# A change to a kernel

A Trainium2 kernel in raw Bass. Each change is traced through the code before it is run; then its result is given, and at the end why.

## The inputs

From the reference program:

~~~python
kernel_name = 'mk_seq_postln_d1_jaxref_r4_6f3937'
_drawn_inputs = setup_inputs
def setup_inputs(seed: int=0):
    np.random.seed(seed)
    _w = jnp.asarray
    def _L0_attn_setup():
        import jax, jax.numpy as jnp
        import numpy as np
        D_MODEL = 256
        N_HEADS = 16
        D_HIDDEN = 1024
        BATCH = 2
        N_CTX = 512
        def _split_heads(t, n_heads):
            B, S, D = t.shape
            return t.reshape(B, S, n_heads, D // n_heads).transpose(0, 2, 1, 3)
        key = jax.random.key(seed)
        ks = jax.random.split(key, 4)
        scale = 0.02
        x = jax.random.normal(ks[0], (BATCH, N_CTX, D_MODEL), dtype=jnp.float32)
        Wk = jax.random.normal(ks[1], (D_MODEL, D_MODEL), dtype=jnp.float32) * scale
        bk = jnp.zeros((D_MODEL,), dtype=jnp.float32)
        Wv = jax.random.normal(ks[2], (D_MODEL, D_HIDDEN), dtype=jnp.float32) * scale
        bv = jnp.zeros((D_HIDDEN,), dtype=jnp.float32)
        Wf = jax.random.normal(ks[3], (D_HIDDEN, D_MODEL), dtype=jnp.float32) * scale
        bf = jnp.zeros((D_MODEL,), dtype=jnp.float32)
        return {'x': x, 'Wk': Wk, 'bk': bk, 'Wv': Wv, 'bv': bv, 'Wf': Wf, 'bf': bf}
    _L0_attn_in = _L0_attn_setup()
    def _L0_ffn_setup():
        import jax, jax.numpy as jnp
        import numpy as np
        DIM = 256
        HIDDEN = 768
        SCALE = 1.0 / 127.0
        def _dequant(w_int, dtype):
            return w_int.astype(dtype) * jnp.asarray(SCALE, dtype)
        key = jax.random.key(seed)
        k_x, k_g, k_u, k_d = jax.random.split(key, 4)
        x = jax.random.normal(k_x, (4, 512, DIM), dtype=jnp.float32)
        w_gate = jax.random.randint(k_g, (HIDDEN, DIM), -127, 128, dtype=jnp.int32)
        w_up = jax.random.randint(k_u, (HIDDEN, DIM), -127, 128, dtype=jnp.int32)
        w_down = jax.random.randint(k_d, (DIM, HIDDEN), -127, 128, dtype=jnp.int32)
        return {'x': x, 'w_gate': w_gate, 'w_up': w_up, 'w_down': w_down}
    _L0_ffn_in = _L0_ffn_setup()
    _d = {'L0_attn_x': _L0_attn_in['x'], 'L0_attn_Wk': _L0_attn_in['Wk'], 'L0_attn_bk': _L0_attn_in['bk'], 'L0_attn_Wv': _L0_attn_in['Wv'], 'L0_attn_bv': _L0_attn_in['bv'], 'L0_attn_Wf': _L0_attn_in['Wf'], 'L0_attn_bf': _L0_attn_in['bf'], 'L0_ffn_w_gate': _L0_ffn_in['w_gate'], 'L0_ffn_w_up': _L0_ffn_in['w_up'], 'L0_ffn_w_down': _L0_ffn_in['w_down']}
    _x0 = _d['L0_attn_x']
    _d['L0_attn_x'] = jax.random.normal(jax.random.fold_in(jax.random.key(seed), 1), (8, 1024, 256), dtype=_x0.dtype)
    del _x0
    return _d
def setup_inputs(seed=0):
    import zlib
    import numpy as np
    out = dict(_drawn_inputs(seed))
    spreads = {'L0_attn_bk': (0.0, 0.8), 'L0_attn_bv': (0.0, 0.372), 'L0_attn_bf': (0.0, 0.1)}
    factors = {'L0_attn_Wk': 5.078, 'L0_attn_Wv': 4.415}
    for name, (base, spread) in spreads.items():
        noise = np.random.default_rng([zlib.crc32(name.encode()), seed]).standard_normal(out[name].shape)
        drawn = base * np.exp(spread * noise) if base else spread * noise
        out[name] = jnp.asarray(drawn.astype(out[name].dtype))
    for name, factor in factors.items():
        out[name] = (out[name] * factor).astype(out[name].dtype)
    return out
~~~

## The kernel

This version passes the check below. Parts that the changes do not touch are left out, as marked.

~~~python
from contextlib import ExitStack
import concourse.bass as bass
from concourse import mybir
F32 = mybir.dt.float32
F32R = mybir.dt.float32r
BF16 = mybir.dt.bfloat16
F16 = mybir.dt.float16
I32 = mybir.dt.int32
ALU = mybir.AluOpType
ACT = mybir.ActivationFunctionType
AX = mybir.AxisListType
P = 128
BANK = 512
MASKED = -1.0e30
EPS = 1.0e-5
HSCALE = 0.125
SQ = 32
LN_EXP = "natural_log_exp_and_others"
QSCALE = 1.0 / 127.0
HSTEP = 64
SROWS = 48
SHROWS = 2
GT = tuple((0, u) for u in range(4)) + tuple((1, u) for u in range(8))
GS = ((0, 0), (4, 0), (5, 0), (2, 0), (6, 0), (7, 0), (1, 0), (4, 1), (5, 1), (3, 0), (6, 1), (7, 1))
NS = 12
NBURST = 8
RINGP = 3
LEAD = 2
PV_AT = (2, 2, 3, 4, 4, 5, 5, 6, 7, 8, 8, 9)
O0_AT = 5
O1_AT = 10
DEN_AT = 11
DEN_COPY_AT = 12
ALONE = 2
JOB_AT = (6, 7, 9)
YSCALE = 2048.0
def walk(eng, steps, first, unroll, rounds, body):
    for r in range(first):
        body(r, 0)
    with eng.Fori(0, rounds) as it:
        for k in range(unroll):
            body(first + k, it)
    for r in range(first + unroll * rounds, steps):
        body(r, 0)
def settle(eng, passed):
    eng.sem_inc(passed, 1)
def after(r, b, lag):
    return divmod(NBURST * r + b - lag, NBURST)
def build(nc, xT, x, Wk, bk, Wv, bv, Wf, bf, wg, wu, wd, out):
    B, D, S = xT.shape
    HV = Wv.shape[1]
    FH = wg.shape[1]
    DH = 16
    H = D // DH
    DV = HV // H
    DC = D // P
    HC = HV // P
    FC = FH // P
    NT = S // P
    PAIRS = B * H // 2
    U = BANK
    UT = U // P
    UNITS = B * S // U
    HPC = P // DH
    assert DH * 8 == P and DV * 2 == P and S == 2 * U and 3 * DH == SROWS and UT == 4
    qd = nc.dram_tensor("q_rows", (3, B, H, DH, S), F32, kind="Internal").ap()
    kd = nc.dram_tensor("k_rows", (3, B, H, DH, S), F32, kind="Internal").ap()
    vd = nc.dram_tensor("v_pairs", (PAIRS, NT, P, P), F32, kind="Internal").ap()
    od = nc.dram_tensor("o_heads", (B, HV, S), F32, kind="Internal").ap()
    sd = nc.dram_tensor("shifts", (PAIRS, 2, SHROWS, S), F32, kind="Internal").ap()
    dd = nc.dram_tensor("denominators", (PAIRS, 2, 2, BANK), F32, kind="Internal").ap()
    rd = nc.dram_tensor("reciprocals", (B, H, S), F32, kind="Internal").ap()
    with ExitStack() as ctx:
        def sb(name, shape, dt, c=ctx):
            return c.enter_context(nc.sbuf_tensor(name, shape, dt))
        def sem(name):
            return ctx.enter_context(nc.semaphore(name))
# ... lines 78 to 103 left out
        RING = 4
        qctx = ExitStack()
        Q = [sb(f"q_stack{i}", [HSTEP + SROWS + SHROWS, S], F32R, qctx) for i in range(RING)]
        qctx.close()
        dn = [dn0, sb("den_wide1", [P, HC, U], F32)]
        K = [sb(f"k_stack{i}", [HSTEP + SROWS + SHROWS, S], F32R) for i in range(RING)]
        V = [sb(f"v_pair{i}", [P, NT, P], F32) for i in range(RING)]
# ... lines 111 to 115 left out
        den_r = sb("den_reciprocal", [P, 8 * S // P], F32)
# ... lines 117 to 122 left out
        def q0_of(t):
            c, u = GT[t]
            return max(BANK * c, P * u)
        def width_of(t):
            return BANK * (GT[t][0] + 1) - q0_of(t)
        W = [sb(f"weights{t}", [P, 2, width_of(t)], F32, abctx) for t in range(NS)]
# ... lines 129 to 150 left out
        rg = [ctx.enter_context(nc.psum_tensor(f"ring{i}", [P, 2, BANK], F32)) for i in range(RINGP)]
        oo = [ctx.enter_context(nc.psum_tensor(f"o_acc{i}", [P, BANK], F32)) for i in range(2)]
# ... lines 153 to 162 left out
        s_wrest = sem("ffn_weights_ready")
        s_passed = {e: sem(f"passed_{e}") for e in ("sp", "act", "pool", "dve")}
# ... lines 165 to 182 left out
        s_st = sem("scoresT_ready")
        s_w = sem("weights_made")
# ... lines 185 to 190 left out
        s_dst = [sem(f"den_stored{i}") for i in range(2)]
        s_dcl = sem("den_compact_loaded")
        s_rec = sem("reciprocals_ready")
        s_rst = sem("reciprocals_stored")
        s_oev = sem("o_copied")
        s_ost = [sem(f"o_stored{i}") for i in range(2)]
# ... lines 197 to 223 left out
        JOBS = [("k", c, 0) for c in range(DC)] + [("v", i, hf) for i in range(UT) for hf in range(2)]
        NB = len(a_banks)
        NJ = len(JOBS)
        NV = NJ - DC
        SHARE = (range(0, 3), range(3, 5), range(5, 8), range(8, 10))
        GROUPS = PAIRS // 4
        def unit_beside(r, it):
            a = r // 4 + ALONE
            return a + it if a < UNITS else None
        def job_at(r, it, b):
            for back in range(2):
                if r - back >= 0 and b + NBURST * back in JOB_AT and unit_beside(r - back, it) is not None:
                    share = SHARE[(r - back) % 4]
                    i = JOB_AT.index(b + NBURST * back) - len(JOB_AT) + len(share)
                    if i >= 0:
                        return share[i], unit_beside(r - back, it)
            return None
        def job_ended(r, it, b):
            return job_at(r, it, b - 1) if b else job_at(r - 1, it, NBURST - 1)
        def bank_of(what, i):
            return rg[(2 * i + (what == "s")) % RINGP]
        def uses(b):
            return [("s" if p % 2 else "t", p // 2) for p in range(RINGP * b, RINGP * (b + 1))]
        def wait_job_copied(eng, a, j):
            if j < DC:
                eng.wait_ge(s_ks, DC * a + j + 1)
            else:
                eng.wait_ge(s_ev, NV * a + j - DC + 1)
        def is_diag(t):
            c, u = GT[t]
            return u >= 4 * c
        def masked(t):
            return sum(is_diag(i) for i in range(t + 1))
        NM = masked(NS - 1)
        ADDS = (1, 2, 3, 7, 8, 9, 10, 11)
        NA = len(ADDS)
        def added(t):
            return sum(i <= t for i in ADDS)
        STEPS_B = PAIRS + 5
        LOOP_B = (STEPS_B, 12, 4, UNITS - ALONE - 4)
        STEPS_C = UNITS + 1
        LOOP_C = (STEPS_C, 3, 2, (UNITS - 6) // 2)
        def unit_of(r, it):
            return r // 2 + it, (r % 2) * U
        @block.sync
        def _(sp):
            def load_x(a, first=False):
                if not first:
                    sp.wait_ge(s_xs, a)
                    settle(sp, s_passed["sp"])
                sp.dma_start(xt[:], xT[bass.ds(a // 2, 1), :, bass.ds(a % 2 * U, U)].rearrange(
                    "o (c p) t -> (o p) c t", p=P)).then_inc(s_xt, 16)
            def store_rows(rows, parts, stored, a):
                for m, split in enumerate(parts):
                    sp.dma_start(rows.rearrange("m b h d t -> m b (h d) t")[m, bass.ds(a // 2, 1), :,
                                                                           bass.ds(a % 2 * U, U)].rearrange(
                        "o (c p) t -> (o p) c t", p=P), split[:].bitcast(F32)).then_inc(stored, 16)
            def store_q(a):
                sp.wait_ge(s_xs, a + 1)
                settle(sp, s_passed["sp"])
                store_rows(qd, (x_hi, x_hi, x_lo), s_qst, a)
            def store_k(a):
                sp.wait_ge(s_ks, DC * (a + 1))
                settle(sp, s_passed["sp"])
                store_rows(kd, (k_hi, k_lo, k_hi), s_kst, a)
            def store_v(a, i):
                sp.wait_ge(s_ev, NV * a + 2 * (i + 1))
                settle(sp, s_passed["sp"])
                sp.dma_start(vd[bass.ds(a // 2 * HC, HC), bass.ds(a % 2 * UT + i, 1)].rearrange(
                    "h o t v -> (o t) h v"), vs[:, i].rearrange("t (h v) -> t h v", v=P)
                    ).then_inc(s_vst[i], 16)
            def load_stacks(r, it):
                n = r + RING * it
                slot = r % RING
                if r % 4 == 0:
                    for stored in (s_qst, s_kst):
                        sp.wait_ge(stored, 16 * 3 * (min(r // 4 + 2, UNITS) + it))
                        settle(sp, s_passed["sp"])
                if r >= RING:
                    sp.wait_ge(s_st, NS * (n - RING + 1))
                    settle(sp, s_passed["sp"])
                for stack, rows in ((Q, qd), (K, kd)):
                    for h in range(2):
                        sp.dma_start(stack[slot][HSTEP * h:HSTEP * h + SROWS, :].bitcast(F32),
                                     rows.rearrange("m b h d t -> m (b h) d t")[:, bass.ds(2 * n + h, 1)].rearrange(
                                         "m o d t -> (o d) m t")).then_inc(s_stack[slot], 16)
            def load_v(r, it):
                n = r + RING * it
                slot = r % RING
                if r % 4 == 0:
                    for stored in s_vst:
                        sp.wait_ge(stored, 16 * (min(r // 4 + 2, UNITS) + it))
                        settle(sp, s_passed["sp"])
                if r >= RING:
                    sp.wait_ge(s_pv, NS * (n - RING + 1))
                    settle(sp, s_passed["sp"])
                sp.dma_start(V[slot][:], vd[bass.ds(n, 1)].rearrange("o k t v -> (o t) k v")
                             ).then_inc(s_v[slot], 16)
            def store_o(r, n):
                sp.wait_ge(s_oev, 2 * (n + 1))
                settle(sp, s_passed["sp"])
                sp.dma_start(od.rearrange("b h t -> (b h) t")[bass.ds(n * P, P), :],
                             osb[r % 2][:]).then_inc(s_ost[r % 2], 16)
            def move_shifts(n):
                sp.wait_ge(s_shs, n + 1)
                settle(sp, s_passed["sp"])
                for i in range(P // SQ):
                    sp.dma_start(sd[bass.ds(n, 1)].rearrange("o h m (u s q) -> (o h m u) s q", s=P // SQ, q=SQ)[:, i],
                                  shiftT[SQ * i:SQ * (i + 1), :].bitcast(F32)).then_inc(s_shd, 16)
            def load_shifts(r, n):
                sp.wait_ge(s_shd, 16 * (P // SQ) * (n + 1))
                settle(sp, s_passed["sp"])
                for h in range(2):
                    row = HSTEP * h + SROWS
                    sp.dma_start(Q[r % RING][row:row + SHROWS, :].bitcast(F32),
                                  sd[bass.ds(n, 1), h].rearrange("o m t -> (o m) t")).then_inc(s_shl[r % RING], 16)
            def store_den(r, n):
                sp.wait_ge(s_dev, n + 1)
                settle(sp, s_passed["sp"])
                sp.dma_start(dd[bass.ds(n, 1)].rearrange("o h c t -> (o h c) t"),
                             den_sb[r % 2][0:P:SQ, :]).then_inc(s_dst[r % 2], 16)
            def load_den(i):
                for stored in s_dst:
                    sp.wait_ge(stored, 16 * 2 * (i + 1))
                    settle(sp, s_passed["sp"])
                sp.dma_start(den_c[:], dd[bass.ds(4 * i, 4)].rearrange("n h c (p f) -> (n h c p) f", f=8 * S // P)
                             ).then_inc(s_dcl, 16)
            def store_rec(i):
                sp.wait_ge(s_rec, i + 1)
                settle(sp, s_passed["sp"])
                sp.dma_start(rd.rearrange("b h (p f) -> (b h p) f", f=8 * S // P)[bass.ds(P * i, P), :],
                             den_r[:]).then_inc(s_rst, 16)
            def attend(r, it):
                n = r + RING * it
                a, k = unit_beside(r, it), r % 4
                if r + 1 < PAIRS:
                    load_stacks(r + 1, it)
                if k == 0 and r >= 4 and unit_beside(r - 4, it) is not None:
                    store_v(unit_beside(r - 4, it), 2)
                    store_v(unit_beside(r - 4, it), 3)
                if r < PAIRS:
                    load_v(r, it)
                if 1 <= r <= PAIRS:
                    move_shifts(n - 1)
                    load_shifts(r - 1, n - 1)
                if a is not None:
                    if k == 1:
                        store_k(a)
                    if k == 2:
                        store_v(a, 0)
                        if r // 4 + ALONE + 1 < UNITS:
                            load_x(a + 1)
                    if k == 3:
                        store_v(a, 1)
                if r % 4 == 3 and 7 <= r < 4 * GROUPS + 7:
                    load_den((r - 7) // 4 + it)
                if 3 <= r < PAIRS + 3:
                    store_o(r - 3, n - 3)
                    store_den(r - 3, n - 3)
                if r % 4 == 1 and 9 <= r < 4 * GROUPS + 9:
                    store_rec((r - 9) // 4 + it)
                if a is not None and k == 0:
                    store_q(a)
                if r == PAIRS - 6:
                    sp.wait_ge(s_job, NJ * UNITS)
                    sp.wait_ge(s_xs, UNITS)
                    sp.wait_ge(s_qst, 16 * 3 * UNITS)
                    sp.wait_ge(s_kst, 16 * 3 * UNITS)
                    for stored in s_vst:
                        sp.wait_ge(stored, 16 * UNITS)
                    for i in range(2):
                        sp.wait_ge(s_ost[i], 16 * (PAIRS // B // 2))
                    sp.wait_ge(s_rst, 16 * 2)
                    load_g(0, 0)
                if r == PAIRS - 4:
                    load_dn(0, 0)
                if r == PAIRS - 2:
                    load_g(1, 0)
                if r == PAIRS + LEAD:
                    sp.wait_ge(s_st, NS * PAIRS)
                    load_dn(1, 0)
            def load_g(r, it):
                b, t0 = unit_of(r, it)
                n = r + 2 * it
                if r >= 2:
                    sp.wait_ge(s_wf, UT * (n - 1))
                    settle(sp, s_passed["sp"])
                    sp.wait_ge(s_y, UT * (n - 1))
                    settle(sp, s_passed["sp"])
                sp.dma_start(g[r % 2][:], od[bass.ds(b, 1), :, t0:t0 + U].rearrange(
                    "o (c p) t -> (o p) c t", p=P)).then_inc(s_g[r % 2], 16)
                sp.dma_start(xn[r % 2][:], x[bass.ds(n * U, U), :].rearrange(
                    "(i p) d -> p i d", p=P)).then_inc(s_xn[r % 2], 16)
            def load_dn(r, it):
                b, t0 = unit_of(r, it)
                n = r + 2 * it
                if r >= 2:
                    sp.wait_ge(s_gn, HC * (n - 1))
                    settle(sp, s_passed["sp"])
                for h in range(2):
                    sp.dma_start(dn[r % 2][DV * h:DV * (h + 1)], rd[bass.ds(b, 1), h:H:2, t0:t0 + U].rearrange(
                        "o c t -> (o c) t").partition_broadcast(DV)).then_inc(s_dn[r % 2], 16)
# ... lines 426 to 433 left out
                load_x(a + 1)
                store_k(a)
                if a == 1:
                    sp.wait_ge(s_krows, 2 * RING)
                    load_stacks(0, 0)
                for i in range(UT):
                    store_v(a, i)
            sp.dma_start(wf_sb[:], Wf.rearrange("(c p) n -> p c n", p=P)).then_inc(s_w_in, 16)
            sp.dma_start(wi_in[0][:].rearrange("p (c n) -> p c n", c=DC),
                         wg.rearrange("(c p) n -> p c n", p=P)).then_inc(s_w_in, 16)
            sp.dma_start(wi_in[1][:].rearrange("p (c n) -> p c n", c=DC),
                         wu.rearrange("(c p) n -> p c n", p=P)).then_inc(s_w_in, 16)
            sp.dma_start(wi_in[2][:].rearrange("p (c n) -> p c n", c=FC),
                         wd.rearrange("(c p) n -> p c n", p=P)).then_inc(s_w_in, 16)
            walk(sp, *LOOP_B, attend)
            store_rec(GROUPS - 1)
            for i in range(2):
                sp.wait_ge(s_ost[i], 16 * PAIRS // 2)
            for i in range(2):
                sp.wait_ge(s_dst[i], 16 * PAIRS // 2)
            sp.wait_ge(s_rst, 16 * GROUPS)
            def finish(r, it):
                n = r + 2 * it
                if r + 2 < UNITS:
                    load_dn(r + 2, it)
                if r + 2 < UNITS:
                    load_g(r + 2, it)
                if r >= 1:
                    sp.wait_ge(s_zn, UT * n)
                    settle(sp, s_passed["sp"])
                    sp.dma_start(out[bass.ds((n - 1) * U, U), :].rearrange("(i p) d -> p i d", p=P),
                                 z[(r - 1) % 2][:]).then_inc(s_out[(r - 1) % 2], 16)
            walk(sp, *LOOP_C, finish)
            for i in range(2):
                sp.wait_ge(s_out[i], 16 * UNITS // 2)
        @block.gpsimd
        def _(pool):
            pool.memset(ident32[:], 0.0).then_inc(s_blank, 1)
            pool.memset(causal[:], 0.0).then_inc(s_blank, 1)
            pool.wait_ge(s_blank, 2)
            pool.affine_select(out=ident32[:], in_=ident32[:], compare_op=ALU.not_equal, fill=1.0, base=0,
                               pattern=[[-1, P]], channel_multiplier=1).then_inc(s_const, 1)
            last = causal[:, BANK - P:BANK]
# ... lines 477 to 485 left out
            def mask(t, rt, n):
                pool.wait_ge(s_w, NS * n + t + 1)
                settle(pool, s_passed["pool"])
                diag = W[t][:, :, 0:P]
                if t == 0:
                    if rt >= 2:
                        pool.wait_ge(s_den, n - 1)
                        settle(pool, s_passed["pool"])
                    pool.affine_select(out=acc0[rt % 2][:, :, 0:P], in_=diag, compare_op=ALU.is_ge, fill=0.0, base=0,
                                       pattern=[[0, 2], [1, P]], channel_multiplier=-1)
                pool.affine_select(out=diag, in_=diag, compare_op=ALU.is_ge, fill=0.0, base=0,
                                   pattern=[[0, 2], [1, P]], channel_multiplier=-1).then_inc(s_sel, 1)
            def add(t, rt, n):
# ... lines 499 to 504 left out
                else:
                    pool.wait_ge(s_w, NS * n + t + 1)
                if t == 7:
                    pool.wait_ge(s_add1, 2 * (n + 1))
# ... lines 509 to 511 left out
                pool.tensor_tensor(dst, other, W[t][:, :, :], ALU.add).then_inc(s_add, 1)
            def attend(r, it):
                n = r + RING * it
                for t in range(NS):
                    if LEAD <= r < PAIRS + LEAD:
                        if is_diag(t):
                            mask(t, r - LEAD, n - LEAD)
                        if t in (2, 3, 4) or t >= 8:
                            add(t - 1, r - LEAD, n - LEAD)
                    if t == 0 and LEAD < r <= PAIRS + LEAD:
                        add(NS - 1, r - LEAD - 1, n - LEAD - 1)
            walk(pool, *LOOP_B, attend)
            def finish(r, it):
                if r >= 1:
                    m = r - 1 + 2 * it
                    for f in range(FC):
                        pool.wait_ge(s_hh, FC * m + f + 1)
                        pool.tensor_tensor(h_lo[:, f], h32[f % 2][:], h_hi[:, f],
                                           ALU.subtract).then_inc(s_hl, 1)
            walk(pool, *LOOP_C, finish)
        @block.tensor
        def _(pe):
            def mm(o, l, r, start, stop):
                return nc.tensor.matmul(o, l, r, start=start, stop=stop)
            def job(j, a, bank, chunks=range(DC)):
                what, i, hf = JOBS[j]
# ... lines 538 to 562 left out
            pe.wait_ge(s_krows, 2 * RING)
            def job_beside(r, it, b):
                found = job_at(r, it, b)
                if found is None:
                    return
                i, a = found
                if i == 0:
                    pe.wait_ge(s_xs, a + 1)
                    wait_job_copied(pe, a - 1, NJ - 1)
                else:
                    wait_job_copied(pe, a, i - 1)
                if b in (6, 7) and r >= LEAD:
                    pe.wait_ge(s_oev, 2 * (r - LEAD + RING * it) + 1)
                job(i, a, oo[0][:])
            def score(j, r, n, it):
                q, k = Q[r % RING], K[r % RING]
                u, kc = GS[j]
                w = min(BANK, P * (u + 1) - BANK * kc)
                if j == 0:
                    pe.wait_ge(s_stack[r % RING], 16 * 4 * (r // RING + it + 1))
                if r >= LEAD and NS * (r - LEAD) + j > 0:
                    pe.wait_ge(s_w, NS * (n - LEAD) + j)
                elif NS * r + j > 1:
                    pe.wait_ge(s_max, NS * n + j - 1)
                for h in range(2):
                    rows = slice(HSTEP * h, HSTEP * h + SROWS)
                    e = mm(bank_of("s", j)[:, h, 0:w], q[rows, P * u:P * (u + 1)], k[rows, BANK * kc:BANK * kc + w],
                           True, True)
                e.then_inc(s_sc, 1)
            def scoreT(t, rt, n, it):
                q, k = Q[rt % RING], K[rt % RING]
                c, u = GT[t]
                if t == 0:
                    pe.wait_ge(s_shl[rt % RING], 16 * 2 * (rt // RING + it + 1))
                if rt + LEAD < PAIRS or (rt + LEAD == PAIRS and t < 2):
                    pe.wait_ge(s_max, NS * (n + LEAD) + t - 1)
                else:
                    pe.wait_ge(s_w, NS * n + t - 2)
                for h in range(2):
                    rows = slice(HSTEP * h, HSTEP * h + SROWS + SHROWS)
                    e = mm(bank_of("t", t)[:, h, 0:width_of(t)], k[rows, P * u:P * (u + 1)],
                           q[rows, q0_of(t):q0_of(t) + width_of(t)], True, True)
                e.then_inc(s_st, 1)
            def weigh(t, r, rp, n, it):
                c, u = GT[t]
                if t == 0:
                    pe.wait_ge(s_v[rp % RING], 16 * (rp // RING + it + 1))
                    found = job_at(r, it, JOB_AT[-1] - NBURST)
                    if found:
                        wait_job_copied(pe, found[1], found[0])
                    if rp >= 1:
                        pe.wait_ge(s_oev, 2 * (n - 1) + 1)
                if t == 4 and rp >= 1:
                    pe.wait_ge(s_dev, n)
                pe.wait_ge(s_w, NS * n + t + 1)
                if is_diag(t):
                    pe.wait_ge(s_sel, NM * n + masked(t))
                for h in range(2):
                    e = mm(oo[c][DV * h:DV * (h + 1), BANK - width_of(t):BANK],
                           V[rp % RING][:, u, DV * h:DV * (h + 1)], W[t][:, h, :], u == 0, u == 4 * c + 3)
                e.then_inc(s_pv, 1)
            def denominators(rn, n):
                pe.wait_ge(s_oev, 2 * (n + 1))
                pe.wait_ge(s_add, NA * (n + 1))
                for h in range(2):
                    for c in range(2):
                        row = SQ * (2 * h + c)
                        e = mm(oo[1][row:row + SQ, :], ones[:], (acc0[rn % 2] if c == 0 else acc1)[:, h, :], True, True)
                e.then_inc(s_den, 1)
            def attend(r, it):
                n = r + RING * it
                for b in range(NBURST):
                    for what, i in uses(b):
                        if what == "t" and LEAD <= r < PAIRS + LEAD:
                            scoreT(i, r - LEAD, n - LEAD, it)
                        if what == "s" and r < PAIRS:
                            score(i, r, n, it)
                    for t in range(NS):
                        back, at = after(r, b, NBURST * LEAD + PV_AT[t])
                        if 0 <= back < PAIRS and at == 0:
                            weigh(t, r, back, n + back - r, it)
                    back, at = after(r, b, NBURST * LEAD + DEN_AT)
                    if 0 <= back < PAIRS and at == 0:
                        denominators(back, n + back - r)
                    job_beside(r, it, b)
            walk(pe, *LOOP_B, attend)
            pe.wait_ge(s_wrest, 3)
            wf_ps, yt_ps, dn_ps = (rg[i][:].rearrange("p h n -> p (h n)") for i in (0, 1, 1))
            gate_ps = [rg[2][:, 0], oo[0][:]]
            up_ps = [rg[2][:, 1], oo[1][:]]
            def wf_product(r, n, tiles):
                for i in tiles:
                    if i == 0 and r > 0:
                        pe.wait_ge(s_y, UT * n)
                    for c in range(HC):
                        if i == 0:
                            pe.wait_ge(s_gelu, HC * n + c + 1)
                        e = mm(wf_ps[:, D * i:D * (i + 1)], g[r % 2][:, c, P * i:P * (i + 1)], wf_sb[:, c],
                               c == 0, c == HC - 1)
                    e.then_inc(s_wf, 1)
            def transpose_y(r, m):
                if r > 0:
                    pe.wait_ge(s_z, UT * m)
                for i in range(UT):
                    pe.wait_ge(s_yn, UT * m + i + 1)
                    for c in range(DC):
                        e = nc.tensor.transpose(yt_ps[:, BANK * c + P * i:BANK * c + P * (i + 1)],
                                                y[r % 2][:, i, P * c:P * (c + 1)], ident32[:])
                e.then_inc(s_yt, 1)
            def gate_up(r, m):
                pe.wait_ge(s_yl, DC * (m + 1))
                if r == 0:
                    pe.wait_ge(s_oev, 2 * PAIRS)
                    pe.wait_ge(s_dev, PAIRS)
                for f in range(FC):
                    if r > 0 or f >= 2:
# ... lines 679 to 681 left out
                        for c in range(DC):
                            for k, part_ in enumerate((y_hi, y_lo)):
                                e = mm(ps, w[:, c, cols], part_[:, c], c + k == 0, c == DC - 1 and k == 1)
                    e.then_inc(s_gu, 1)
            def down(m):
                for i in range(UT):
                    for f in range(FC):
                        if i == 0:
                            pe.wait_ge(s_hl, FC * m + f + 1)
                        for k, part_ in enumerate((h_hi, h_lo)):
                            e = mm(dn_ps[:, D * i:D * (i + 1)], part_[:, f, P * i:P * (i + 1)], wd_sb[:, f],
                                   f + k == 0, f == FC - 1 and k == 1)
                    e.then_inc(s_dn_ps, 1)
            def finish(r, it):
                n = r + 2 * it
                if r < UNITS:
                    wf_product(r, n, (0, 1))
                if r >= 1:
                    transpose_y(r - 1, n - 1)
                if r < UNITS:
                    wf_product(r, n, (2,))
                if r >= 1:
                    gate_up(r - 1, n - 1)
                if r < UNITS:
                    wf_product(r, n, (3,))
                if r >= 1:
                    down(n - 1)
            walk(pe, *LOOP_C, finish)
        @block.scalar
        def _(act):
            def copy(o, i):
                return nc.scalar.activation(o, i, ACT.Copy)
            act.preload_act_table_set(LN_EXP)
            def copy_v(j, a, bank, first=False):
                what, i, hf = JOBS[j]
                act.wait_ge(s_job, NJ * a + j + 1)
                if not first and hf == 0:
                    act.wait_ge(s_vst[i], 16 * a)
                copy(vs[:, i, BANK * hf:BANK * (hf + 1)], bank).then_inc(s_ev, 1)
# ... lines 721 to 724 left out
            act.wait_ge(s_const, 4)
            act.wait_ge(s_wrest, 3)
            def exponent(t, rt, n):
                act.wait_ge(s_st, NS * n + t + 1)
                if rt >= 1:
                    act.wait_ge(s_pv, NS * (n - 1) + t + 1)
                    if t in (4, 5, 6):
                        act.wait_ge(s_add1, 2 * (n - 1) + (1 if t < 6 else 2))
                    else:
                        act.wait_ge(s_add, NA * (n - 1) + added(max(t, 1)))
                nc.scalar.activation(W[t][:, :, :], bank_of("t", t)[:, :, 0:width_of(t)], ACT.Exp).then_inc(s_w, 1)
            def copy_o(c, ro, n, it):
                act.wait_ge(s_pv, NS * n + (NS if c else 4))
                if c == 0 and ro >= 2:
                    act.wait_ge(s_ost[ro % 2], 16 * (ro // 2 + (RING // 2) * it))
                copy(osb[ro % 2][:, BANK * c:BANK * (c + 1)], oo[c][:]).then_inc(s_oev, 1)
            def copy_den(rn, n, it):
                act.wait_ge(s_den, n + 1)
                if rn >= 2:
                    act.wait_ge(s_dst[rn % 2], 16 * (rn // 2 + (RING // 2) * it))
                copy(den_sb[rn % 2][:], oo[1][:]).then_inc(s_dev, 1)
            def gelus(r, n, slices=range(HC)):
                for c in slices:
                    act.wait_ge(s_gn, HC * n + c + 1)
                    nc.scalar.activation(g[r % 2][:, c], g[r % 2][:, c], ACT.Gelu,
                                         bias=bv_sb[:, c:c + 1]).then_inc(s_gelu, 1)
            def attend(r, it):
                n = r + RING * it
                for b in range(NBURST):
                    ended = job_ended(r, it, b)
                    if ended and ended[0] >= DC:
                        copy_v(ended[0], ended[1], oo[0][:])
                    back, at = after(r, b, NBURST * LEAD + DEN_COPY_AT)
                    if 0 <= back < PAIRS and at == 0:
                        copy_den(back, n + back - r, it)
                    for what, t in uses(b):
                        if what == "t" and LEAD <= r < PAIRS + LEAD:
                            exponent(t, r - LEAD, n - LEAD)
                    back, at = after(r, b, NBURST * LEAD + O0_AT)
                    if 0 <= back < PAIRS and at == 0:
                        copy_o(0, back, n + back - r, it)
                    back, at = after(r, b, NBURST * LEAD + O1_AT)
                    if 0 <= back < PAIRS and at == 0:
                        copy_o(1, back, n + back - r, it)
                    if r == PAIRS + LEAD and b == 0:
                        gelus(0, 0, range(3))
                    if r == PAIRS + LEAD and b == 3:
                        gelus(0, 0, range(3, HC))
            walk(act, *LOOP_B, attend)
            gate_ps = [rg[2][:, 0], oo[0][:]]
            def finish(r, it):
                n = r + 2 * it
                if r >= 1:
                    m = n - 1
                    act.wait_ge(s_yt, m + 1)
                    for c in range(DC):
                        nc.scalar.activation(y_hi[:, c], rg[1][:, c], ACT.Copy,
                                             scale=YSCALE).then_inc(s_yh, 1)
                    for f in range(FC + 1):
                        if f < FC:
                            act.wait_ge(s_gu, FC * m + f + 1)
                            nc.scalar.activation(sg[f % 2][:], gate_ps[f % 2], ACT.Silu,
                                                 scale=QSCALE / YSCALE).then_inc(s_si, 1)
                        if f > 0:
                            if f == 1 and r >= 2:
                                act.wait_ge(s_dn_ps, UT * m)
                            act.wait_ge(s_h, FC * m + f)
                            copy(h_hi[:, f - 1], h32[(f - 1) % 2][:]).then_inc(s_hh, 1)
                if r + 1 < UNITS:
                    gelus(r + 1, n + 1)
                a0, a1 = (0 if r < UNITS else UT), (2 * UT if r >= 1 else UT)
                act.preload_act_table_set(LN_EXP)
                act.wait_ge(s_mv, n + 1)
                nc.scalar.activation(lnvar[:, a0:a1], mv[:, a0:a1, 1], ACT.Ln, bias=eps_sb[:]).then_inc(s_lv, 1)
                act.wait_ge(s_lv, n + 1)
                nc.scalar.activation(rstd0[:, a0:a1], lnvar[:, a0:a1], ACT.Exp, scale=-0.5).then_inc(s_r0, 1)
            walk(act, *LOOP_C, finish)
        @block.vector
        def _(dve):
# ... lines 804 to 806 left out
            def split_weights(k, hi, lo, landed, loaded):
                dve.wait_ge(loaded, 16)
                v.tensor_copy(hi[:], landed[:]).then_inc(s_w_hi, 1)
                dve.wait_ge(s_w_hi, k + 1)
                v.tensor_tensor(lo[:], landed[:], hi[:].bitcast(F32), ALU.subtract).then_inc(s_wkv, 1)
            def ffn_weights():
                dve.wait_ge(s_w_in, 16 * 6)
                for dst, src in ((wg_sb, wi_in[0]), (wu_sb, wi_in[1]), (wd_sb, wi_in[2])):
                    v.tensor_copy(dst[:].rearrange("p c n -> p (c n)"), src[:]).then_inc(s_wrest, 1)
            def x_part1(a, first=False):
                dve.wait_ge(s_xt, 16 * (a + 1))
                if not first:
                    dve.wait_ge(s_job, NJ * a)
                    dve.wait_ge(s_qst, 16 * 3 * a)
                v.tensor_copy(x_hi[:], xt[:]).then_inc(s_xhi, 1)
            def x_part2(a):
                dve.wait_ge(s_xhi, a + 1)
                v.tensor_tensor(x_lo[:], xt[:], x_hi[:].bitcast(F32), ALU.subtract).then_inc(s_xs, 1)
            def k_part1(a, c, bank, first=False):
                dve.wait_ge(s_job, NJ * a + c + 1)
                if not first:
                    dve.wait_ge(s_kst, 16 * 3 * a)
                v.tensor_scalar(k_hi[:, c], bank, bk_sb[:, c:c + 1], None, ALU.add).then_inc(s_khi, 1)
            def k_part2(a, c, bank):
                dve.wait_ge(s_khi, DC * a + c + 1)
                v.scalar_tensor_tensor(k_lo[:, c], bank, bk_sb[:, c:c + 1], k_hi[:, c].bitcast(F32),
                                       ALU.add, ALU.subtract).then_inc(s_ks, 1)
# ... lines 834 to 846 left out
            def top(j, r, n):
                u, kc = GS[j]
                w = min(BANK, P * (u + 1) - BANK * kc)
                dve.wait_ge(s_sc, NS * n + j + 1)
                if kc == 0 and u >= 4:
                    v.tensor_reduce(part[r % 2][:, u - 4, :], bank_of("s", j)[:, :, 0:w], AX.X, ALU.max).then_inc(s_max, 1)
                    return
                settle(dve, s_passed["dve"])
                if kc == 1:
                    dve.wait_ge(s_max, NS * n + GS.index((u, 0)) + 1)
                    settle(dve, s_passed["dve"])
                for h in range(2):
                    e = v.tensor_tensor_reduce(
                        out=scrap[j % 2][h][:, 0:w], in0=bank_of("s", j)[:, h, 0:w], in1=causal[:, BANK - w:BANK], scale=1.0,
                        scalar=part[r % 2][:, u - 4, h:h + 1] if kc else MASKED, op0=ALU.add, op1=ALU.max,
                        accum_out=rowmax[r % 2][:, h, u:u + 1])
                e.then_inc(s_max, 1)
            def shift_hi(r, n):
                dve.wait_ge(s_max, NS * (n + 1))
                if r >= 1:
                    dve.wait_ge(s_shs, n)
                v.tensor_copy(shift_parts[:, :, 0], rowmax[r % 2][:]).then_inc(s_shp, 1)
            def shift_lo(r, n):
                dve.wait_ge(s_shp, 2 * n + 1)
                v.tensor_tensor(shift_parts[:, :, 1], rowmax[r % 2][:], shift_parts[:, :, 0].bitcast(F32),
                                ALU.subtract).then_inc(s_shp, 1)
            def shift_turn(r, n):
                dve.wait_ge(s_shp, 2 * n + 2)
                if r >= 1:
                    dve.wait_ge(s_shd, 16 * (P // SQ) * n)
                settle(dve, s_passed["dve"])
                v.transpose(shiftT[:].bitcast(F32),
                            shift_parts[:].rearrange("p h m u -> p (h m u)").bitcast(F32)).then_inc(s_shs, 1)
            def begin_sum(rt, n):
                dve.wait_ge(s_w, NS * n + 6)
                if rt >= 1:
                    dve.wait_ge(s_den, n)
                v.tensor_tensor(acc1[:], W[4][:], W[5][:], ALU.add).then_inc(s_add1, 1)
            def carry_sum(n):
                dve.wait_ge(s_w, NS * n + 7)
                dve.wait_ge(s_add1, 2 * n + 1)
                v.tensor_tensor(acc1[:], acc1[:], W[6][:], ALU.add).then_inc(s_add1, 1)
            def reciprocals(i, first):
                dve.wait_ge(s_dcl, 16 * (i + 1))
                if not first:
                    dve.wait_ge(s_rst, 16 * i)
                v.reciprocal(den_r[:], den_c[:]).then_inc(s_rec, 1)
            def norm(r, it, slices):
                n = r + 2 * it
                for c in slices:
                    if c == 0:
                        dve.wait_ge(s_dn[r % 2], 32 * (r // 2 + it + 1))
                        dve.wait_ge(s_g[r % 2], 16 * (r // 2 + it + 1))
                    v.tensor_tensor(g[r % 2][:, c], g[r % 2][:, c], dn[r % 2][:, c], ALU.mult).then_inc(s_gn, 1)
            def attend(r, it):
                n = r + RING * it
                a, k = unit_beside(r, it), r % 4
                for b in range(NBURST):
                    ended = job_ended(r, it, b)
                    if ended and ended[0] < DC:
                        k_part1(ended[1], ended[0], oo[0][:])
                        k_part2(ended[1], ended[0], oo[0][:])
                    if b == 5 and LEAD <= r < PAIRS + LEAD:
                        carry_sum(n - LEAD)
                    for what, j in uses(b):
                        if what == "s" and r < PAIRS:
                            top(j, r, n)
                    if b == 4 and LEAD <= r < PAIRS + LEAD:
                        begin_sum(r - LEAD, n - LEAD)
                    if a is not None and k == 0:
                        if b == 2:
                            x_part1(a)
                        if b == 4:
                            x_part2(a)
                    if b == 2 and 1 <= r <= PAIRS:
                        shift_hi(r - 1, n - 1)
                        shift_lo(r - 1, n - 1)
                        shift_turn(r - 1, n - 1)
                    if b == 7 and PAIRS <= r < PAIRS + 2:
                        norm(0, 0, range(4 * (r - PAIRS), 4 * (r - PAIRS + 1)))
                    if b == 7 and r == 0:
                        ffn_weights()
                    if b == 5 and k == 0 and 8 <= r < 4 * GROUPS + 8:
                        reciprocals((r - 8) // 4 + it, r == 8)
            walk(dve, *LOOP_B, attend)
            for i in range(2):
                dve.wait_ge(s_ost[i], 16 * PAIRS // 2)
            for i in range(2):
                dve.wait_ge(s_dst[i], 16 * PAIRS // 2)
            wf_ps, yt_ps, dn_ps = (rg[i][:].rearrange("p h n -> p (h n)") for i in (0, 1, 1))
            up_ps = [rg[2][:, 1], oo[1][:]]
            def statistics(i, src, made_, count):
                dve.wait_ge(made_, count)
                return v.bn_stats(stats[:, i], src)
            def finish(r, it):
                n = r + 2 * it
                w, f0 = r < UNITS, r >= 1
                def add_x(tiles):
                    for i in tiles:
                        dve.wait_ge(s_wf, UT * n + (i | 1) + 1)
                        v.tensor_tensor(y_pre[:, i], wf_ps[:, D * i:D * (i + 1)], xn[r % 2][:, i],
                                        ALU.add).then_inc(s_y, 1)
                if f0:
                    m = n - 1
# ... lines 951 to 963 left out
                if f0:
                    if r >= 2:
                        dve.wait_ge(s_zn, UT * m)
                    for f in range(FC):
# ... lines 968 to 972 left out
                        if r + 1 < UNITS:
                            norm(r + 1, it, (f,) if f < FC - 1 else range(f, HC))
                elif r + 1 < UNITS:
                    norm(r + 1, it, range(HC))
                if w:
                    add_x((2, 3))
# ... lines 979 to 996 left out
                dve.wait_ge(s_r0, n + 1)
                sl = slice(a0, a1)
                v.scalar_tensor_tensor(newt[:, 0, sl], mv[:, sl, 1], EPS, rstd0[:, sl],
                                       ALU.add, ALU.mult).then_inc(s_nw, 1)
                dve.wait_ge(s_nw, 4 * n + 1)
                v.tensor_tensor(newt[:, 1, sl], newt[:, 0, sl], rstd0[:, sl], ALU.mult).then_inc(s_nw, 1)
                dve.wait_ge(s_nw, 4 * n + 2)
                v.tensor_scalar(newt[:, 2, sl], newt[:, 1, sl], -0.5, 1.5, ALU.mult, ALU.add).then_inc(s_nw, 1)
                dve.wait_ge(s_nw, 4 * n + 3)
                v.tensor_tensor(rstd[:, sl], newt[:, 2, sl], rstd0[:, sl], ALU.mult).then_inc(s_nw, 1)
                dve.wait_ge(s_nw, 4 * n + 4)
                if w:
                    for i in range(UT):
                        v.tensor_scalar(y[r % 2][:, i], y_pre[:, i], mv[:, i, 0:1], rstd[:, i:i + 1],
                                        ALU.subtract, ALU.mult).then_inc(s_yn, 1)
                if f0:
                    if r >= 3:
                        dve.wait_ge(s_out[(r - 1) % 2], 16 * ((r - 1) // 2 + it))
                    for i in range(UT):
                        a = UT + i
                        v.tensor_scalar(z[(r - 1) % 2][:, i], z_pre[:, i], mv[:, a, 0:1], rstd[:, a:a + 1],
                                        ALU.subtract, ALU.mult).then_inc(s_zn, 1)
            walk(dve, *LOOP_C, finish)
def kernel(**inputs):
    import concourse.bacc as bacc
    import numpy as np
    from concourse.bass_utils import run_bass_kernel_spmd
    a = {k.removeprefix("L0_"): np.asarray(v) for k, v in inputs.items()}
    x = a["attn_x"]
    arrays = {
        "xT": np.ascontiguousarray(x.transpose(0, 2, 1)),
# ... lines 1028 to 1033 left out
    }
    nc = bacc.Bacc("TRN2", target_bir_lowering=False, num_devices=1)
    args = [nc.dram_tensor(f"in_{n}", v.shape, mybir.dt.from_np(v.dtype), kind="ExternalInput").ap()
            for n, v in arrays.items()]
    out = nc.dram_tensor("out", (x.shape[0] * x.shape[1], x.shape[2]), F32, kind="ExternalOutput").ap()
    build(nc, *args, out)
    r = run_bass_kernel_spmd(nc, [{f"in_{n}": v for n, v in arrays.items()}], core_ids=[0])
    return r.results[0]["out"].reshape(x.shape)
~~~

## The check

Each version is built for the chip and then run in the instruction-level simulator with its race detector on. The run must end, and the outputs must be finite and agree with the reference within bounds. A version can fail by a data race, a semaphore race, a deadlock, NaN or inf, wrong values, a read of memory that it has not written, or a refusal by the build. The simulator fills memory that was never written with NaN and refuses most reads of bytes that still belong to an earlier tile.

## Change 1, to the kernel above

~~~diff
--- before.py
+++ after.py
@@ -356,6 +356,9 @@
             def attend(r, it):
                 n = r + RING * it
                 a, k = unit_beside(r, it), r % 4
+                if r == PAIRS + LEAD:
+                    sp.wait_ge(s_st, NS * PAIRS)
+                    load_dn(1, 0)
                 if r + 1 < PAIRS:
                     load_stacks(r + 1, it)
                 if k == 0 and r >= 4 and unit_beside(r - 4, it) is not None:
@@ -399,9 +402,6 @@
                     load_dn(0, 0)
                 if r == PAIRS - 2:
                     load_g(1, 0)
-                if r == PAIRS + LEAD:
-                    sp.wait_ge(s_st, NS * PAIRS)
-                    load_dn(1, 0)
             def load_g(r, it):
                 b, t0 = unit_of(r, it)
                 n = r + 2 * it
@@ -446,18 +446,20 @@
             sp.dma_start(wi_in[2][:].rearrange("p (c n) -> p c n", c=FC),
                          wd.rearrange("(c p) n -> p c n", p=P)).then_inc(s_w_in, 16)
             walk(sp, *LOOP_B, attend)
-            store_rec(GROUPS - 1)
             for i in range(2):
                 sp.wait_ge(s_ost[i], 16 * PAIRS // 2)
             for i in range(2):
                 sp.wait_ge(s_dst[i], 16 * PAIRS // 2)
-            sp.wait_ge(s_rst, 16 * GROUPS)
             def finish(r, it):
                 n = r + 2 * it
                 if r + 2 < UNITS:
                     load_dn(r + 2, it)
                 if r + 2 < UNITS:
                     load_g(r + 2, it)
+                if r == 0:
+                    store_rec(GROUPS - 1)
+                if r == 1:
+                    sp.wait_ge(s_rst, 16 * GROUPS)
                 if r >= 1:
                     sp.wait_ge(s_zn, UT * n)
                     settle(sp, s_passed["sp"])
@@ -629,24 +631,6 @@
                         row = SQ * (2 * h + c)
                         e = mm(oo[1][row:row + SQ, :], ones[:], (acc0[rn % 2] if c == 0 else acc1)[:, h, :], True, True)
                 e.then_inc(s_den, 1)
-            def attend(r, it):
-                n = r + RING * it
-                for b in range(NBURST):
-                    for what, i in uses(b):
-                        if what == "t" and LEAD <= r < PAIRS + LEAD:
-                            scoreT(i, r - LEAD, n - LEAD, it)
-                        if what == "s" and r < PAIRS:
-                            score(i, r, n, it)
-                    for t in range(NS):
-                        back, at = after(r, b, NBURST * LEAD + PV_AT[t])
-                        if 0 <= back < PAIRS and at == 0:
-                            weigh(t, r, back, n + back - r, it)
-                    back, at = after(r, b, NBURST * LEAD + DEN_AT)
-                    if 0 <= back < PAIRS and at == 0:
-                        denominators(back, n + back - r)
-                    job_beside(r, it, b)
-            walk(pe, *LOOP_B, attend)
-            pe.wait_ge(s_wrest, 3)
             wf_ps, yt_ps, dn_ps = (rg[i][:].rearrange("p h n -> p (h n)") for i in (0, 1, 1))
             gate_ps = [rg[2][:, 0], oo[0][:]]
             up_ps = [rg[2][:, 1], oo[1][:]]
@@ -660,6 +644,29 @@
                         e = mm(wf_ps[:, D * i:D * (i + 1)], g[r % 2][:, c, P * i:P * (i + 1)], wf_sb[:, c],
                                c == 0, c == HC - 1)
                     e.then_inc(s_wf, 1)
+            def attend(r, it):
+                n = r + RING * it
+                for b in range(NBURST):
+                    for what, i in uses(b):
+                        if what == "t" and LEAD <= r < PAIRS + LEAD:
+                            scoreT(i, r - LEAD, n - LEAD, it)
+                        if what == "s" and r < PAIRS:
+                            score(i, r, n, it)
+                    for t in range(NS):
+                        back, at = after(r, b, NBURST * LEAD + PV_AT[t])
+                        if 0 <= back < PAIRS and at == 0:
+                            weigh(t, r, back, n + back - r, it)
+                        if r == PAIRS + LEAD and b == 0 and t == 9:
+                            pe.wait_ge(s_wrest, 3)
+                            pe.wait_ge(s_w, NS * (PAIRS - 1) + 10)
+                            wf_product(0, 0, (0,))
+                    if r == PAIRS + LEAD and b in (1, 3, 4):
+                        wf_product(0, 0, (max(b - 1, 1),))
+                    back, at = after(r, b, NBURST * LEAD + DEN_AT)
+                    if 0 <= back < PAIRS and at == 0:
+                        denominators(back, n + back - r)
+                    job_beside(r, it, b)
+            walk(pe, *LOOP_B, attend)
             def transpose_y(r, m):
                 if r > 0:
                     pe.wait_ge(s_z, UT * m)
@@ -694,6 +701,8 @@
                     e.then_inc(s_dn_ps, 1)
             def finish(r, it):
                 n = r + 2 * it
+                if r == 0:
+                    return
                 if r < UNITS:
                     wf_product(r, n, (0, 1))
                 if r >= 1:
@@ -767,9 +776,7 @@
                     if 0 <= back < PAIRS and at == 0:
                         copy_o(1, back, n + back - r, it)
                     if r == PAIRS + LEAD and b == 0:
-                        gelus(0, 0, range(3))
-                    if r == PAIRS + LEAD and b == 3:
-                        gelus(0, 0, range(3, HC))
+                        gelus(0, 0)
             walk(act, *LOOP_B, attend)
             gate_ps = [rg[2][:, 0], oo[0][:]]
             def finish(r, it):
@@ -922,17 +929,13 @@
                         shift_hi(r - 1, n - 1)
                         shift_lo(r - 1, n - 1)
                         shift_turn(r - 1, n - 1)
-                    if b == 7 and PAIRS <= r < PAIRS + 2:
-                        norm(0, 0, range(4 * (r - PAIRS), 4 * (r - PAIRS + 1)))
+                    if b in (3, 7) and r == PAIRS:
+                        norm(0, 0, range(b - 3, b + 1))
                     if b == 7 and r == 0:
                         ffn_weights()
-                    if b == 5 and k == 0 and 8 <= r < 4 * GROUPS + 8:
+                    if b == 5 and k == 0 and 8 <= r < 4 * GROUPS + 5:
                         reciprocals((r - 8) // 4 + it, r == 8)
             walk(dve, *LOOP_B, attend)
-            for i in range(2):
-                dve.wait_ge(s_ost[i], 16 * PAIRS // 2)
-            for i in range(2):
-                dve.wait_ge(s_dst[i], 16 * PAIRS // 2)
             wf_ps, yt_ps, dn_ps = (rg[i][:].rearrange("p h n -> p (h n)") for i in (0, 1, 1))
             up_ps = [rg[2][:, 1], oo[1][:]]
             def statistics(i, src, made_, count):
@@ -1009,6 +1012,8 @@
                     for i in range(UT):
                         v.tensor_scalar(y[r % 2][:, i], y_pre[:, i], mv[:, i, 0:1], rstd[:, i:i + 1],
                                         ALU.subtract, ALU.mult).then_inc(s_yn, 1)
+                if r == 0:
+                    reciprocals(GROUPS - 1, False)
                 if f0:
                     if r >= 3:
                         dve.wait_ge(s_out[(r - 1) % 2], 16 * ((r - 1) // 2 + it))
~~~

### Trace

1. The diff, hunk by hunk.
 - SP `attend`: the wait `s_st >= NS*PAIRS` and `load_dn(1, 0)` (writes `dn[1]`, increments `s_dn[1]`) move to the top of step r = PAIRS+LEAD.
 - SP tail: `store_rec(GROUPS-1)` moves into `finish` r = 0, and the wait on `s_rst` moves into r = 1.
 - PE: `wf_product(0, 0, ...)` moves into `attend` r = PAIRS+LEAD. It writes `rg[0]`, reads `g[0]` and `wf_sb`, and increments `s_wf`. `finish` returns at r = 0, and `s_wrest` is waited for earlier.
 - ACT: all of `gelus(0, 0)` runs at b = 0.
 - DVE: `norm(0, 0, ...)` runs at r = PAIRS, b = 3 and 7. The bound on `reciprocals` changes from `+8` to `+5`. Two pairs of waits (`s_ost`, `s_dst`) go. `finish` r = 0 gains `reciprocals(GROUPS - 1, False)`, which touches `den_r`, `den_c` and `s_rec`.

2. Sizes. B = 8, S = 1024, H = 16, so PAIRS = 64, UNITS = 16, GROUPS = 16 and STEPS_B = 69. LOOP_B is (69, 12, 4, 10): r = 0..11 static, 12..15 with it = 0..9, then r = 52..68 with it = 0. LOOP_C is (17, 3, 2, 5), and r = 0 is static.

3. SP at r = 66. Could the early wait for `s_st >= 768` block SP on itself? `scoreT` runs for LEAD <= r < 66, so pair 63's last one is at PE r = 65. It needs the shifts that SP loads at r = 64. Nothing SP issues at r = 66 is needed. `dn[1]` lies over the Q ring (16 KiB each), whose last readers are those matmuls, so the same wait still guards it.

4. PE at r = 66, b = 0. Pair 63 reaches `weigh(t)` where 8r + b = 504 + 16 + PV_AT[t]. For t = 9 and 10 that is 528, so r = 66, b = 0; t = 11 falls at b = 1. The hook after t = 9 waits for `s_w >= 12*63+10 = 766`. `bank_of("t", 9)` is `rg[18 % 3]` = `rg[0]`; t = 10 is `rg[2]` and t = 11 is `rg[1]`. So t = 9 is the last user of `rg[0]`, and its ACT read is finished at 766. The score uses of `rg[0]` ended with pair 63's scores, and later `scoreT` calls waited on `s_max`. The bank is free.

5. Can that product wait for ever? It needs `s_gelu` up to 8. ACT does `gelus(0, 0)` at r = 66, b = 0, before `copy_o(1)` at b = 2, and waits only for `s_gn` up to 8. DVE gives those at r = 64: b = 3 gives slices 0..3, b = 7 gives 4..7. `norm` needs `s_g[0] >= 16` (SP r = 58) and `s_dn[0] >= 32` (SP r = 60). No cycle appears. `wf_sb` has landed because `s_wrest >= 3` follows `s_w_in >= 96`.

6. Tiles: b = 0 gives 0, b = 1 gives max(0,1) = 1, b = 3 gives 2, b = 4 gives 3. `s_wf` reaches 4, as `add_x` expects, and `finish` r = 0 on PE adds none. Tiles 0, 1 share one bank and 2, 3 the other. DVE waits for `(i | 1) + 1`, so it reads a bank only when both its tiles are done.

7. `denominators(63)` falls at 8r + b = 531, r = 66, b = 3, and waits for `s_oev >= 128`. ACT's `copy_o(1)` at b = 2 needs `s_pv >= 768`, which PE gives at b = 1. `copy_den` is at b = 4. SP then stores at r = 66 and runs `load_den(15)` at r = 67, waiting for 512 on each `s_dst`. All of these counts are reached.

8. SP tail and DRAM `rd`. `load_dn(2)` and `load_dn(3)` now precede the wait `s_rst >= 256`. Both read batch 1, groups 2 and 3. `store_rec(14)` waited for `s_rec >= 15`, whose producer waited for `s_rst >= 224`, so those rows have landed. From r = 2 on, the wait in r = 1 covers the rest.

9. DVE removed waits. `s_ost` and `s_dst` may have protected buffers laid over `osb` or `den_sb`. Those allocations are left out, so this is not decided.

10. How often does `reciprocals(15)` run? In `attend` the condition is `b == 5 and k == 0 and 8 <= r < 4 * GROUPS + 5`, so r < 69. Step r = 68 exists, has k = 0 and satisfies 68 < 69, giving (68-8)//4 = 15. It still runs there, taking `s_rec` to 16. `finish` at r = 0 runs `reciprocals(GROUPS - 1, False)` again. It waits for `s_dcl >= 256` (already met) and `s_rst >= 240`, writes `den_r` a second time and takes `s_rec` to 17.

11. Is the second write ordered against the store? `store_rec(15)` waits for `s_rec >= 16`, met by the first reciprocal, then its DMA reads `den_r` and takes `s_rst` to 256. SP issues it after `load_g(2, 0)`, which waits for `s_y >= 4`, given by DVE's `add_x` in the same `finish` r = 0. DVE then goes through statistics, `s_r0`, `s_nw` and `s_yn` to the second `reciprocals`. Its only wait on the store semaphore is 240, which store 14 already meets. Nothing printed makes DVE wait for 256. By the Trainium skill's page on DMA, only the full completion increment shows that a transfer is over, so issue of the store proves nothing. The DMA read of `den_r` and the DVE write of `den_r` are unordered.

12. Could the store instead be bound to follow the second write? Its threshold of 16 is met by the first, so no. The values are the same both times, so the numbers would come out right, but the access pair is still a race. `s_rec` increments come from one engine in order, so its waits are not ambiguous.

13. Forecast: no deadlock was found on the moved PE, ACT and SP work. The fault met on every schedule is the duplicate `reciprocals(15)`, whose write to `den_r` is unordered with the last reciprocal store's read. The race detector is expected to report it.

Verdict before the run: it fails with a data race (chance of passing: 7 in 100).

### Result

The version failed with a data race.

~~~text
RaceCondition: Single-core race (core 0)
WRITE(den_reciprocal) without proper synchronization with prior op READ(den_reciprocal) that updates reciprocals_stored to 256, but this WRITE only waited on reciprocals_stored >= 240. The prior op is SDMA packets on HWDGE queue of SP (qSPDynamicHW) engines 0,1,2,3,4,5,6,7,8,9,10,11,12,13,14,15 (#1060 on engine 0).
Prior Instruction I-1447 :  SP DMACopy out=[dt.float32@reciprocals_set+122880:[[64, 128], [1, 64]]] in=[dt.float32@den_reciprocal_set:[[64, 128], [1, 64]]] queue=qSPDynamicHW mode=Copy oob_is_err=True cce_op=AluOpType.bypass single_packet=False ant_dge_precooked=True  update:S[reciprocals_stored]+=16
Current Instruction I-13806 : DVE Reciprocal wait:S[reciprocals_stored]>=240 out=[dt.float32@den_reciprocal_set:[[64, 128], [1, 64]]] in=[dt.float32@den_compact_set:[[64, 128], [1, 64]]]  update:S[reciprocals_ready]++1
~~~

## Trying a fix

Step 10 found this: `4 * GROUPS + 5` is 69, so r = 68 still runs `reciprocals(15)` and `finish` repeats it. Step 11's missing order is the message's pair: the DVE write waits for `reciprocals_stored` 240, the store's read reaches 256. The repair must leave only the moved call.

~~~diff
--- before.py
+++ after.py
@@ -934,5 +934,5 @@
                     if b == 7 and r == 0:
                         ffn_weights()
-                    if b == 5 and k == 0 and 8 <= r < 4 * GROUPS + 5:
+                    if b == 5 and k == 0 and 8 <= r < 4 * GROUPS + 4:
                         reciprocals((r - 8) // 4 + it, r == 8)
             walk(dve, *LOOP_B, attend)
~~~

Step r = 64 now gives reciprocal 14 and `finish` at r = 0 gives 15 alone, so `s_rec` ends at 16 and the last store waits for the only write. No wait cycle appears. The new risk is that DVE no longer waits for `s_dcl` 256 before the first writes of `finish`; that wait also implied `s_dst`. A left-out buffer laid over `den_sb` could then race. This is possible but not the likelier outcome. Chance of passing: 72 in 100.

The patched version passed the check.

The run confirms that one reciprocal of group 15 is enough and that its store is ordered after it; the patched version was not run on a chip. The patch cures the fault and gives up no part of the change: the last reciprocal stays in `finish`. The forecast's risk for a left-out buffer over `den_sb` was a guess, and the check reported no such race.

## Why change 1 failed

The rule is the DMA page's of the Trainium skill: only the full completion increment shows that a DMA is over. Before the change, group 15 had a single reciprocal, at r = 68, and no later write of `den_r` followed its store, so nothing had to wait for that store before writing the buffer again.

On a chip the two accesses could overlap as well, but `den_c` is not reloaded in between. The second reciprocal would store the same bytes and no later wait depends on 17. By the code, the checker objects and the output would not change (not run).

The trace in hindsight. The forecast before the first run was right. Steps 10 and 11 decided it, the one by testing 68 < 69 and the other by setting the wait of 240 against the store's 256. Step 12 rightly excluded the opposite order.

Step 9 rested on left-out allocations and stayed undecided. The patched version keeps those `s_ost` and `s_dst` waits removed, and the check reported no fault from their loss. Its pass likewise supports steps 3 to 8 on the moved `load_dn`, `wf_product` and `gelus` work, in the simulator only.

To carry over. When the last trip of a looped job is moved to a later phase, evaluate the old guard at the loop's final step to see that the trip is really gone. The trip left behind can meet the consumer's threshold early and leave the moved trip's write unordered with the consumer's DMA.
